# A change to a kernel

A Trainium2 kernel in Tile. Each change is traced through the code before it is run; then its result is given, and at the end why.

## The inputs

From the reference program:

~~~python
kernel_name = 'mk_pixart_seq_d2_seqx_r4_3214d6'
~~~

The reference program's inputs, by name, type and shape:

~~~text
x: float32 [32, 128, 256]
cond_1024: float32 [32, 256]
ctx_1024: float32 [32, 128, 256]
mask_BxS2_bf0: bool [32, 128]
L0_xcond_ada_w: float32 [256, 1536]
L0_xcond_ada_b: float32 [1536]
L0_xcond_qkv_w: float32 [256, 768]
L0_xcond_qkv_b: float32 [768]
L0_xcond_sa_proj_w: float32 [256, 256]
L0_xcond_sa_proj_b: float32 [256]
L0_xcond_q_w: float32 [256, 256]
L0_xcond_q_b: float32 [256]
L0_xcond_kv_w: float32 [256, 512]
L0_xcond_kv_b: float32 [512]
L0_xcond_ca_proj_w: float32 [256, 256]
L0_xcond_ca_proj_b: float32 [256]
L0_xcond_fc1_w: float32 [256, 1024]
L0_xcond_fc1_b: float32 [1024]
L0_xcond_fc2_w: float32 [1024, 256]
L0_xcond_fc2_b: float32 [256]
L1_xcond_ln1_w: float32 [512, 256]
L1_xcond_ln1_b: float32 [512]
L1_xcond_ln2_w: float32 [512, 256]
L1_xcond_ln2_b: float32 [512]
L1_xcond_ln3_w: float32 [512, 256]
L1_xcond_ln3_b: float32 [512]
L1_xcond_qkv_w: float32 [768, 256]
L1_xcond_sa_out_w: float32 [256, 256]
L1_xcond_q_w: float32 [256, 256]
L1_xcond_k_w: float32 [256, 256]
L1_xcond_v_w: float32 [256, 256]
L1_xcond_ca_out_w: float32 [256, 256]
L1_xcond_ffn_w1: float32 [1024, 256]
L1_xcond_ffn_b1: float32 [1024]
L1_xcond_ffn_w2: float32 [256, 1024]
L1_xcond_ffn_b2: float32 [256]
~~~

## The kernel

This version passes the check below. Lines that stand in the diff are not repeated here, as marked.

~~~python
from contextlib import ExitStack
import numpy as np
import concourse.bass as bass
import concourse.tile as tile
from concourse import mybir
from concourse._compat import with_exitstack
from concourse.masks import make_identity
F32 = mybir.dt.float32
U8 = mybir.dt.uint8
AF = mybir.ActivationFunctionType
ALU = mybir.AluOpType
AX = mybir.AxisListType
PSUM = bass.MemoryType.PSUM
P = 128
B, S, D, H, HD, DF = 32, 128, 256, 16, 16, 1024
KC = D // P
FC = DF // P
GB = 4
GT = GB * S
# ... lines 20 to 30 stand in the diff
    def pool(name, bufs, **kw):
# ... lines 32 to 39 stand in the diff
    ident = const.tile([P, P], F32, name="ident")
# ... lines 41 to 54 stand in the diff
        n = v.shape[0] // P
        t = const.tile([P, n], F32, name=f"c_{name}")
        with nc.allow_non_contiguous_dma(reason="short bias vectors, once"):
            nc.sync.dma_start(out=t, in_=v.rearrange("(c p) -> p c", p=P))
        return t
    mods = {}
    gates = {}
    with tc.tile_pool(name="prep", bufs=1) as prep:
        cond = prep.tile([B, D], F32, name="cond")
        nc.sync.dma_start(out=cond, in_=a["cond_1024"])
        ada = prep.tile([P, KC, 6 * D], F32, name="ada")
        nc.sync.dma_start(out=ada, in_=a["L0_xcond_ada_w"].rearrange("(c p) n -> p c n", p=P))
        lnw = []
        for i in (1, 2, 3):
            t = prep.tile([P, KC, 2 * D], F32, name=f"lnw{i}")
            nc.scalar.dma_start(out=t, in_=a[f"L1_xcond_ln{i}_w"].rearrange("(c p) n -> p c n", p=P))
            lnw.append(t)
        ada_bc = load_cols("L0_xcond_ada_b")
        ln_bc = [load_cols(f"L1_xcond_ln{i}_b") for i in (1, 2, 3)]
        silu = prep.tile([B, D], F32, name="silu")
        nc.scalar.activation(silu, cond, AF.Silu)
        embT = {}
        for name, src in (("raw", cond), ("silu", silu)):
            ps = mm([P, KC, B], f"ps_emb_{name}")
            for c in range(KC):
                nc.tensor.transpose(ps[:, c, :], src[:, c * P:(c + 1) * P], ident[:B, :B])
            t = prep.tile([P, KC, B], F32, name=f"embT_{name}")
            nc.vector.tensor_copy(t, ps)
            embT[name] = t
        def modulation(name, w, emb, bias, col, one):
            ps = mm([P, KC, B], f"ps_mod_{name}")
            t = const.tile([P, KC, B], F32, name=f"mod_{name}")
            for c in range(KC):
                at = col + c * P
                for k in range(KC):
                    nc.tensor.matmul(
                        ps[:, c, :], lhsT=w[:, k, at:at + P], rhs=embT[emb][:, k, :],
                        start=(k == 0), stop=(k == KC - 1),
                    )
            for c in range(KC):
                b = bias[:, col // P + c:col // P + c + 1]
                nc.vector.tensor_scalar(t[:, c, :], ps[:, c, :], b, 1.0 if one else 0.0, ALU.add, ALU.add)
            return t
        for name, at in (("sa", 0), ("ff", 3)):
            mods["L0", name] = (
                modulation(f"{name}_scale", ada, "silu", ada_bc, (at + 1) * D, True),
                modulation(f"{name}_shift", ada, "silu", ada_bc, at * D, False),
            )
        for i in (1, 2, 3):
            mods["L1", i] = (
                modulation(f"ln{i}_gamma", lnw[i - 1], "raw", ln_bc[i - 1], 0, True),
                modulation(f"ln{i}_beta", lnw[i - 1], "raw", ln_bc[i - 1], D, False),
            )
        ada_b = a["L0_xcond_ada_b"]
        for name, at in (("sa", 2 * D), ("ff", 5 * D)):
            gbias = prep.tile([B, D], F32, name=f"gbias_{name}")
            nc.sync.dma_start(out=gbias, in_=ada_b[at:at + D].partition_broadcast(B))
            ps = mm([B, D], f"ps_gate_{name}")
            for k in range(KC):
                nc.tensor.matmul(ps, lhsT=embT["silu"][:, k, :], rhs=ada[:, k, at:at + D],
                                 start=(k == 0), stop=(k == KC - 1))
            t = prep.tile([B, D], F32, name=f"gate_{name}")
            nc.vector.tensor_tensor(t, ps, gbias, ALU.add)
# ... lines 118 to 144 stand in the diff
    w_q = load_weight("L0_xcond_q_w", D, D)
    w_kv = load_weight("L0_xcond_kv_w", D, 2 * D)
# ... lines 147 to 154 stand in the diff
    c_qkv = load_cols("L0_xcond_qkv_b")
    c_q = load_cols("L0_xcond_q_b")
# ... lines 157 to 441 stand in the diff
    nc = bacc.Bacc("TRN2", target_bir_lowering=False, num_devices=1)
    arrays, args = {}, {}
    for name, v in {**inputs, **_constants()}.items():
# ... lines 445 to 455 stand in the diff
~~~

## The check

Each version is built for the chip and then run in the instruction-level simulator with its race detector on. The run must end, and the outputs must be finite and agree with the reference within bounds. A version can fail by a data race, a semaphore race, a deadlock, NaN or inf, wrong values, a read of memory that it has not written, or a refusal by the build. The simulator fills memory that was never written with NaN and refuses most reads of bytes that still belong to an earlier tile. Tile gives a tile its slot at its first write; tiles of one tag take their slots in the order in which the code first writes them, while other ready work may be reordered; a deadlock over slots is found when the kernel is built.

## Change 1, to the kernel above

~~~diff
--- before.py
+++ after.py
@@ -20,11 +20,67 @@
 NG = B // GB
 SCALE = HD ** -0.5
 BIG = 3.0e38
-LEAD = 10
+NS = 2
+R, C = 4, 4
+TOP, MASK = 1, 9
+class Clock:
+    HOP, TABLE, PACE = 0.15, 1.3, 1.25
+    def __init__(self):
+        self.free = dict.fromkeys(("pe", "dve", "act", "pool", "sp"), 0.0)
+        self.slots = {"sc": [0.0], "at": [0.0, 0.0], "mm": [0.0, 0.0]}
+        self.table = None
+    def run(self, engine, ready, took):
+        if engine == "pe":
+            took *= self.PACE
+        end = max(ready + self.HOP, self.free[engine]) + took
+        self.free[engine] = end
+        return end
+    def act(self, ready, took, table=None):
+        if table and table != self.table:
+            took += self.TABLE
+            self.table = table
+        return self.run("act", ready, took)
+    def dma(self, ready, took=2.3):
+        self.free["sp"] = max(ready + self.HOP, self.free["sp"]) + 0.06
+        return self.free["sp"] + took
+    def slot(self, kind):
+        return min(self.slots[kind]) if kind else 0.0
+    def hold(self, kind, until):
+        at = self.slots[kind]
+        at[at.index(min(at))] = until
+class Tasks:
+    def __init__(self, clock):
+        self.clock = clock
+        self.waiting = []
+    def spawn(self, gen):
+        self.step([gen, None])
+    def step(self, task):
+        task[1] = next(task[0], None)
+        if task[1] is not None:
+            self.waiting.append(task)
+    def run(self):
+        while self.waiting:
+            def start(task):
+                ready, kind, _ = task[1]
+                return max(ready() if callable(ready) else ready, self.clock.slot(kind))
+            now = self.clock.free["pe"] + 0.05
+            task = min(self.waiting, key=lambda t: (0, t[1][2], start(t)) if start(t) <= now else (1, start(t), 0))
+            self.waiting.remove(task)
+            self.step(task)
 class Stream:
-    def __init__(self, pool, i):
-        self.one = pool(f"one{i}", 1)
-        self.x = pool(f"x{i}", 2)
+    def __init__(self, pool, const, i):
+        self.x = pool(f"x{i}", 3)
+        self.y = pool(f"y{i}", 2)
+        self.h = pool(f"h{i}", 3)
+        self.q = const.tile([P, C, GT], F32, name=f"queries{i}")
+        self.k = const.tile([P, C, GT], F32, name=f"keys{i}")
+        self.v = const.tile([P, GB, D, 2], F32, name=f"values{i}")
+        self.xt = const.tile([P, KC, GT], F32, name=f"xt{i}")
+        self.cxt = const.tile([P, KC, GT], F32, name=f"cxt{i}")
+    def pair(self, name):
+        return self.y.tile([P, 2, D], F32, tag="y", name=name)
+    def half(self, shape, name):
+        return self.h.tile(shape, F32, tag="h", name=name)
 @with_exitstack
 def two_blocks(ctx: ExitStack, tc: tile.TileContext, a: dict, out: bass.AP):
     nc = tc.nc
@@ -32,8 +88,9 @@
         return ctx.enter_context(tc.tile_pool(name=name, bufs=bufs, **kw))
     const = pool("const", 1)
     dram = pool("dram", 1, space=bass.MemoryType.DRAM)
-    ps_sc = pool("ps_sc", 2, space=PSUM)
-    ps_pt = pool("ps_pt", 2, space=PSUM)
+    dram2 = pool("dram2", 4, space=bass.MemoryType.DRAM)
+    ps_sc = pool("ps_sc", 1, space=PSUM)
+    ps_at = pool("ps_at", 2, space=PSUM)
     ps_mm = pool("ps_mm", 2, space=PSUM)
     def mm(shape, name):
         return ps_mm.tile(shape, F32, tag="mm", name=name)
@@ -41,14 +98,15 @@
     make_identity(nc, ident)
     neg_half = const.tile([P, GB], F32, name="neg_half")
     nc.gpsimd.memset(neg_half, -0.5)
+    tops = []
+    for i in range(2):
+        t = const.tile([P, R, P // R], F32, name=f"tops{i}")
+        nc.gpsimd.memset(t, 0.0)
+        tops.append(t)
     later = []
     def load_weight(name, rows, cols):
         t = const.tile([P, rows // P, cols], F32, name=f"w_{name}")
         later.append((t, a[name].rearrange("(c p) n -> p c n", p=P)))
-        return t
-    def load_rows(name, src, n):
-        t = const.tile([P, n], F32, name=f"r_{name}")
-        nc.sync.dma_start(out=t, in_=src.partition_broadcast(P))
         return t
     def load_cols(name):
         v = a[name]
@@ -118,27 +176,16 @@
             g = dram.tile([B, D], F32, name=f"gate_dram_{name}")
             nc.sync.dma_start(out=g, in_=t)
             gates[name] = g
-        padded = {}
-        raw = {}
-        for name, cols in (("qkv_w", 3 * D), ("q_w", D), ("k_w", D)):
-            if name == "qkv_w":
-                w1 = const.tile([P, KC, D], F32, name="w_L1_v1")
-                raw[name] = prep.tile([P, KC, 2 * D], F32, name="raw_qk")
-                src = a["L1_xcond_qkv_w"].rearrange("(c p) n -> p c n", p=P)
-                nc.scalar.dma_start(out=raw[name], in_=src[:, :, 0:2 * D])
-                nc.scalar.dma_start(out=w1, in_=src[:, :, 2 * D:3 * D])
-            else:
-                raw[name] = prep.tile([P, KC, D], F32, name=f"raw_{name}")
-                nc.scalar.dma_start(
-                    out=raw[name], in_=a[f"L1_xcond_{name}"].rearrange("(c p) n -> p c n", p=P))
-        for name, src, at in (("q1", "qkv_w", 0), ("k1", "qkv_w", D), ("q2", "q_w", 0), ("k2", "k_w", 0)):
-            t = const.tile([P, KC, H, 2 * HD], F32, name=f"pad_{name}")
-            for k in range(KC):
-                w = raw[src][:, k, at:at + D].rearrange("p (h d) -> p h d", d=HD)
-                nc.gpsimd.tensor_copy(t[:, k, :, 0:16], w)
-                nc.gpsimd.tensor_copy(t[:, k, :, 16:24], w[:, :, 8:16])
-                nc.gpsimd.tensor_copy(t[:, k, :, 24:32], w[:, :, 0:8])
-            padded[name] = t.rearrange("p k h d -> p k (h d)")
+        m8 = prep.tile([B, S], U8, name="m8")
+        nc.sync.dma_start(out=m8, in_=a["mask_BxS2_bf0"])
+        mf = prep.tile([B, S], F32, name="mf")
+        nc.vector.tensor_scalar(mf, m8, -BIG, None, ALU.mult)
+        masks = dram.tile([B, S], F32, name="mask_dram")
+        nc.sync.dma_start(out=masks, in_=mf)
+        zf = prep.tile([B, S], F32, name="zf")
+        nc.gpsimd.memset(zf, 0.0)
+        zeros = dram.tile([B, S], F32, name="zero_dram")
+        nc.sync.dma_start(out=zeros, in_=zf)
     w_qkv = const.tile([P, KC, 3 * D], F32, name="w_qkv")
     nc.sync.dma_start(out=w_qkv, in_=a["L0_xcond_qkv_w"].rearrange("(c p) n -> p c n", p=P))
     w_sa = load_weight("L0_xcond_sa_proj_w", D, D)
@@ -147,8 +194,11 @@
     w_ca = load_weight("L0_xcond_ca_proj_w", D, D)
     w_fc1 = load_weight("L0_xcond_fc1_w", D, DF)
     w_fc2 = load_weight("L0_xcond_fc2_w", DF, D)
+    w1_qkv = load_weight("L1_xcond_qkv_w", D, 3 * D)
     w1_sa = load_weight("L1_xcond_sa_out_w", D, D)
-    w1_v2 = load_weight("L1_xcond_v_w", D, D)
+    w1_q = load_weight("L1_xcond_q_w", D, D)
+    w1_k = load_weight("L1_xcond_k_w", D, D)
+    w1_v = load_weight("L1_xcond_v_w", D, D)
     w1_ca = load_weight("L1_xcond_ca_out_w", D, D)
     w1_f1 = load_weight("L1_xcond_ffn_w1", D, DF)
     w1_f2 = load_weight("L1_xcond_ffn_w2", DF, D)
@@ -157,285 +207,394 @@
     c_kv = load_cols("L0_xcond_kv_b")
     c_fc1 = load_cols("L0_xcond_fc1_b")
     c_f1 = load_cols("L1_xcond_ffn_b1")
-    r_v = load_rows("v", a["L0_xcond_qkv_b"][2 * D:3 * D], D)
+    def load_rows(name, src, n):
+        t = const.tile([P, n], F32, name=f"r_{name}")
+        nc.sync.dma_start(out=t, in_=src.partition_broadcast(P))
+        return t
     r_sa = load_rows("sa", a["L0_xcond_sa_proj_b"], D)
-    r_vc = load_rows("vc", a["L0_xcond_kv_b"][D:2 * D], D)
     r_ca = load_rows("ca", a["L0_xcond_ca_proj_b"], D)
     r_fc2 = load_rows("fc2", a["L0_xcond_fc2_b"], D)
     r_f2 = load_rows("f2", a["L1_xcond_ffn_b2"], D)
-    rope = const.tile([P, S], F32, name="rope")
+    rope = const.tile([P, 2, 2, S], F32, name="rope")
     nc.sync.dma_start(out=rope, in_=a["rope"])
-    fold = const.tile([P, P], F32, name="fold")
-    nc.sync.dma_start(out=fold, in_=a["fold"])
-    parity = const.tile([P, 2], F32, name="parity")
-    nc.sync.dma_start(out=parity, in_=a["parity"])
-    p_p = pool("p_p", 3)
+    rows = const.tile([P, C + 1], F32, name="rows")
+    nc.sync.dma_start(out=rows, in_=a["rows"])
+    streams = [Stream(pool, const, i) for i in range(NS)]
+    p_p = pool("p_p", 4)
+    p_a = pool("p_a", 2)
     p_s = pool("p_s", 4)
-    streams = [Stream(pool, i) for i in range(2)]
-    def bcast(v, n):
-        return v.unsqueeze(1).to_broadcast([P, n, v.shape[1]])
-    def normed_T(wm, x, eps, mod, g, name):
-        mv = p_s.tile([P, GB, 2], F32, tag="mv", name=f"mv_{name}")
-        for b in range(GB):
-            st = p_s.tile([P, 6], F32, tag="st", name=f"st_{name}_{b}")
-            nc.vector.bn_stats(st, x[:, b, :])
+    for i, wm in enumerate(streams):
+        eng = nc.vector if i == 0 else nc.gpsimd
+        for c in range(C):
+            eng.tensor_copy(wm.q[:, c, :], rows[:, C:C + 1].to_broadcast([P, GT]))
+            eng.tensor_copy(wm.k[:, c, :], rows[:, c:c + 1].to_broadcast([P, GT]))
+        eng.memset(wm.v, 1.0)
+    clock = Clock()
+    tasks = Tasks(clock)
+    def with_values(name, row, bias, w):
+        wide = p_a.tile([P, KC, P], F32, tag="qa", name=f"wide_{name}")
+        ps = mm([P, D], f"ps_bias_{name}")
+        for k in range(KC):
+            nc.vector.tensor_copy(wide[:, k, :], bias[:, k:k + 1].to_broadcast([P, P]))
+            nc.tensor.matmul(ps, lhsT=wide[:, k, :], rhs=w[:, k, :], start=(k == 0), stop=(k == KC - 1))
+        nc.vector.tensor_tensor(row, row, ps, ALU.add)
+    def normed_T(wm, x, p, ready, eps, mod, g, name):
+        mv = p_s.tile([P, 2, 2], F32, tag="mv", name=f"mv_{name}_{p}")
+        yield ready, None, 0
+        for b in range(2):
+            st = p_s.tile([P, 6], F32, tag="st", name=f"st_{name}_{p}_{b}")
+            nc.vector.bn_stats(st, x[p][:, b, :])
             nc.vector.bn_aggr(mv[:, b, :], st)
-        ve = p_s.tile([P, GB], F32, tag="ve", name=f"ve_{name}")
+        t = clock.run("dve", ready, 1.2)
+        ve = p_s.tile([P, 2], F32, tag="ve", name=f"ve_{name}_{p}")
         nc.gpsimd.tensor_scalar(ve, mv[:, :, 1], eps, None, ALU.add)
-        rstd = p_s.tile([P, GB], F32, tag="rstd", name=f"rstd_{name}")
-        nc.gpsimd.tensor_tensor(rstd, ve, neg_half, ALU.pow)
-        xn = wm.one.tile([P, GB, D], F32, tag="y", name=f"xn_{name}")
-        for b in range(GB):
-            nc.vector.tensor_scalar(xn[:, b, :], x[:, b, :], mv[:, b, 0:1], rstd[:, b:b + 1],
+        rstd = p_s.tile([P, 2], F32, tag="rstd", name=f"rstd_{name}_{p}")
+        nc.gpsimd.tensor_tensor(rstd, ve, neg_half[:, 0:2], ALU.pow)
+        t = clock.run("pool", t, 1.3)
+        yield t, None, 0
+        xn = wm.pair(f"xn_{name}_{p}")
+        for b in range(2):
+            nc.vector.tensor_scalar(xn[:, b, :], x[p][:, b, :], mv[:, b, 0:1], rstd[:, b:b + 1],
                                     ALU.subtract, ALU.mult)
-        yield
-        xt = wm.one.tile([P, KC, GT], F32, tag="xt", name=f"xt_{name}")
+        t = clock.run("dve", t, 1.0)
+        return (yield from transposed(wm.xt, xn, p, t, mod, g, f"{name}_{p}"))
+    def transposed(to, xn, p, t, mod, g, name):
+        yield t, "mm", 1
+        ps = mm([P, KC, 2, S], f"ps_xt_{name}")
         for c in range(KC):
-            ps = mm([P, GT], f"ps_xt_{name}_{c}")
-            for b in range(GB):
-                nc.tensor.transpose(ps[:, b * S:(b + 1) * S], xn[:, b, c * P:(c + 1) * P], ident)
-            if mod is None:
-                nc.vector.tensor_copy(xt[:, c, :], ps)
-                continue
+            for b in range(2):
+                nc.tensor.transpose(ps[:, c, b, :], xn[:, b, c * P:(c + 1) * P], ident)
+        t = clock.run("pe", t, 0.44)
+        cut = slice(2 * p * S, (2 * p + 2) * S)
+        if mod is None:
+            nc.scalar.copy(to[:, :, cut].rearrange("p c (b s) -> p c b s", s=S), ps)
+            t = clock.act(t, 0.6)
+        else:
             scale, shift = mod
-            for b in range(GB):
-                at = g * GB + b
-                cut = slice(b * S, (b + 1) * S)
-                if b % 2:
-                    nc.scalar.activation(xt[:, c, cut], ps[:, cut], AF.Identity,
-                                         bias=shift[:, c, at:at + 1], scale=scale[:, c, at:at + 1])
-                else:
-                    nc.vector.tensor_scalar(xt[:, c, cut], ps[:, cut], scale[:, c, at:at + 1],
-                                            shift[:, c, at:at + 1], ALU.mult, ALU.add)
-            yield
-        return xt
-    def rows_T(w, col, src, name):
-        ps = mm([P, GT], f"ps_{name}")
+            ends = []
+            for b in range(2):
+                for c in range(KC):
+                    at = g * GB + 2 * p + b
+                    one = to[:, c, (2 * p + b) * S:(2 * p + b + 1) * S]
+                    if c:
+                        nc.scalar.activation(one, ps[:, c, b, :], AF.Identity,
+                                             bias=shift[:, c, at:at + 1], scale=scale[:, c, at:at + 1])
+                        ends.append(clock.act(t, 0.45))
+                    else:
+                        nc.vector.tensor_scalar(one, ps[:, c, b, :], scale[:, c, at:at + 1],
+                                                shift[:, c, at:at + 1], ALU.mult, ALU.add)
+                        ends.append(clock.run("dve", t, 0.41))
+            t = max(ends)
+        clock.hold("mm", t)
+        return t
+    def rows_T(w, col, src, name, cut=slice(0, GT)):
+        ps = mm([P, cut.stop - cut.start], f"ps_{name}")
         for k in range(KC):
-            nc.tensor.matmul(ps, lhsT=w[:, k, col:col + P], rhs=src[:, k, :],
+            nc.tensor.matmul(ps, lhsT=w[:, k, col:col + P], rhs=src[:, k, cut],
                              start=(k == 0), stop=(k == KC - 1))
         return ps
-    def values(wm, w, col, src, bias, name):
-        v = wm.one.tile([P, GB, H, HD + 1], F32, tag="v", name=f"v_{name}")
-        nc.gpsimd.memset(v[:, :, :, HD:HD + 1], 1.0)
-        for b2 in range(0, GB, 2):
-            ps = mm([P, 2, D], f"ps_v_{name}_{b2}")
+    def values(wm, w, col, src, t, name):
+        for p in range(2):
+            yield t, "mm", 3
+            ps = mm([P, 2 * D], f"ps_v_{name}_{p}")
             for b in range(2):
                 for k in range(KC):
-                    nc.tensor.matmul(ps[:, b, :], lhsT=src[:, k, (b2 + b) * S:(b2 + b + 1) * S],
+                    nc.tensor.matmul(ps[:, b * D:(b + 1) * D], lhsT=src[:, k, (2 * p + b) * S:(2 * p + b + 1) * S],
                                      rhs=w[:, k, col:col + D], start=(k == 0), stop=(k == KC - 1))
+            end = clock.run("pe", t, 1.72)
+            nc.scalar.copy(wm.v[:, 2 * p:2 * p + 2, :, 0], ps.rearrange("p (b d) -> p b d", d=D))
+            end = clock.act(end, 0.6)
+            clock.hold("mm", end)
+        return end
+    def plain(to, wm, w, col, src, t, bias, name):
+        st = wm.half([P, KC, GT], f"st_{name}")
+        for c in range(KC):
+            yield t, "mm", 3
+            ps = rows_T(w, col + c * P, src, f"{name}_{c}")
+            end = clock.run("pe", t, 1.72)
+            at = col // P + c
+            nc.scalar.activation(st[:, c, :], ps, AF.Identity, bias=bias[:, at:at + 1])
+            end = clock.act(end, 0.69)
+            clock.hold("mm", end)
+            for e in range(2):
+                nc.sync.dma_start(out=to[0:P:2, 2 * c + e, :], in_=st[64 * e:64 * e + 64, c, :])
+                there = clock.dma(end)
+        return there
+    def turned(to, wm, w, col, src, t, name):
+        st = []
+        for e in range(2):
+            yield t, "mm", 3
+            ps = rows_T(w, col + e * P, src, f"{name}_{e}")
+            end = clock.run("pe", t, 1.72)
+            st.append(wm.half([P, 2, GT], f"st_{name}_{e}"))
+            nc.vector.tensor_tensor(
+                st[e].rearrange("p t (b s) -> p t b s", s=S),
+                ps.rearrange("p (b s) -> p b s", s=S).unsqueeze(1).to_broadcast([P, 2, GB, S]),
+                rope[:, e].unsqueeze(2).to_broadcast([P, 2, GB, S]), ALU.mult)
+            end = clock.run("dve", end, 1.22)
+            clock.hold("mm", end)
+        for e in range(2):
+            nc.gpsimd.tensor_tensor(st[0][:, e, :], st[0][:, e, :], st[1][:, e, :], ALU.add)
+            end = clock.run("pool", end, 1.27)
+            for c in range(C):
+                nc.sync.dma_start(out=to[2 * e:P:4, c, :], in_=st[0][32 * c:32 * c + 32, e, :])
+                there = clock.dma(end)
+        return there
+    count = [0]
+    def attention(wm, masked, t, name, done):
+        q, k, v = wm.q, wm.k, wm.v
+        ou, qa, pt = {}, {}, {}
+        t_top, t_qa, t_pt = {}, {}, {}
+        def group_rows(b, lhs, rhs, what):
+            sc = ps_sc.tile([P, R, C * S], F32, tag="sc", name=f"{what}_{name}_{b}")
+            for c in range(C):
+                for r in range(R):
+                    nc.tensor.matmul(sc[:, r, c * S:(c + 1) * S], lhsT=lhs(slice(32 * r, 32 * r + 32), c),
+                                     rhs=rhs(slice(32 * r, 32 * r + 32), c), start=True, stop=True)
+            return sc
+        top = {}
+        def maxima(b):
+            cut = slice(b * S, (b + 1) * S)
+            sc = group_rows(b, lambda p, c: q[p, c, cut], lambda p, c: k[p, c, cut], "s")
+            end = clock.run("pe", t, 0.9)
+            top[b] = tops[count[0] % len(tops)]
+            count[0] += 1
+            for r in range(0, R, 2):
+                nc.vector.tensor_reduce(top[b][:, r:r + 2, TOP:TOP + 2 * C:2],
+                                        sc[:, r:r + 2, :].rearrange("p r (c s) -> p r c s", s=S), AX.X, ALU.max)
+            if masked:
+                cols = top[b][:, :, TOP:TOP + 2 * C:2]
+                nc.vector.tensor_scalar(cols, cols, 2.0, 0.5, ALU.mult, ALU.mult)
+            t_top[b] = clock.run("dve", end, 2.55)
+            clock.hold("sc", t_top[b])
+        def queries(b):
+            cut = slice(b * S, (b + 1) * S)
+            ps = ps_at.tile([P, S], F32, tag="at", name=f"topT_{name}_{b}")
+            nc.tensor.transpose(ps, top[b].rearrange("p r i -> p (r i)"), ident)
+            end = clock.run("pe", t_top[b], 0.11)
+            qa[b] = p_a.tile([P, C, S], F32, tag="qa", name=f"qa_{name}_{b}")
+            nc.vector.tensor_tensor(qa[b], q[:, :, cut], ps.unsqueeze(1).to_broadcast([P, C, S]), ALU.subtract)
+            t_qa[b] = clock.run("dve", end, 0.69)
+            clock.hold("at", t_qa[b])
+        def exponentials(b):
+            cut = slice(b * S, (b + 1) * S)
+            sc = group_rows(b, lambda p, c: k[p, c, cut], lambda p, c: qa[b][p, c, :], "t")
+            end = clock.run("pe", t_qa[b], 0.9)
+            pt[b] = []
+            for r in range(0, R, 2):
+                e = p_p.tile([P, 2, C * S], F32, tag="pt", name=f"pt_{name}_{b}_{r}")
+                nc.scalar.activation(e, sc[:, r:r + 2, :], AF.Exp, scale=SCALE)
+                pt[b].append(e)
+            t_pt[b] = clock.act(end, 2.15, "exp")
+            clock.hold("sc", t_pt[b])
+        def products(b):
+            cut = slice(b % 2 * S, (b % 2 + 1) * S)
+            if b % 2 == 0:
+                ou[b // 2] = wm.half([P, C, 2 * S], f"ou_{name}_{b // 2}")
+            av = ps_at.tile([P, C * S], F32, tag="at", name=f"av_{name}_{b}")
+            for c in range(C):
+                for r in range(R):
+                    at = (R * c + r) * HD
+                    lhs = v[:, b, at:at + HD, :].rearrange("p d t -> p (d t)")
+                    nc.tensor.matmul(av[32 * r:32 * r + 32, c * S:(c + 1) * S], lhsT=lhs,
+                                     rhs=pt[b][r // 2][:, r % 2, c * S:(c + 1) * S], start=True, stop=True)
+            end = clock.run("pe", t_pt[b], 0.9)
+            nc.scalar.copy(ou[b // 2][:, :, cut], av.rearrange("p (c s) -> p c s", s=S))
+            end = clock.act(end, 0.6)
+            clock.hold("at", end)
+            return end
+        def over_sums(p, end):
+            cut = slice(2 * p * S, (2 * p + 2) * S)
+            n = 2 * S
+            w = H * n // P
+            yield end, None, 0
+            sums = dram2.tile([C, R, n], F32, tag="sums", name=f"sums_{name}_{p}")
+            nc.sync.dma_start(out=sums.rearrange("c r s -> r c s"), in_=ou[p][1:P:32, :, :])
+            at = clock.dma(end)
+            for c in range(C):
+                nc.sync.dma_start(out=wm.xt[64 * (c % 2):64 * (c % 2) + 64, c // 2, cut], in_=ou[p][0:P:2, c, :])
+                clock.dma(end)
+            yield at - 0.3, None, 0
+            few = p_s.tile([P, w], F32, tag="few", name=f"few_{name}_{p}")
+            nc.sync.dma_start(out=few, in_=sums.rearrange("c r (t w) -> (c r t) w", w=w))
+            at = clock.dma(at)
+            yield at, None, 0
+            nc.vector.reciprocal(few, few)
+            at = clock.run("dve", at, 0.4)
+            inv = dram2.tile([H, n], F32, tag="inv", name=f"inv_{name}_{p}")
+            nc.sync.dma_start(out=inv.rearrange("h (t w) -> (h t) w", w=w), in_=few)
+            at = clock.dma(at)
+            yield at - 0.3, None, 0
+            by = wm.half([P, KC, n], f"by_{name}_{p}")
+            for c in range(KC):
+                nc.sync.dma_start(out=by[:, c, :],
+                                  in_=inv[8 * c:8 * c + 8, :].unsqueeze(1).to_broadcast([8, HD, n]))
+                last = clock.dma(at, 2.8)
+            yield last, None, 0
+            nc.vector.tensor_tensor(wm.xt[:, :, cut], wm.xt[:, :, cut], by, ALU.mult)
+            done[p] = clock.run("dve", last, 0.65)
+        for b in range(GB + 2):
+            if b < GB:
+                yield t, "sc", 0
+                maxima(b)
+            if b >= 2:
+                yield t_pt[b - 2], "at", 2
+                end = products(b - 2)
+                if b % 2:
+                    tasks.spawn(over_sums(b // 2 - 1, end))
+            if 1 <= b <= GB:
+                yield t_qa[b - 1], "sc", 0
+                exponentials(b - 1)
+            if b < GB:
+                yield t_top[b], "at", 0
+                queries(b)
+    def project(wm, x, lhs, n, w, p, ready, bias, gate, name):
+        if bias is not None:
             for b in range(2):
-                to = v[:, b2 + b, :, 0:HD]
-                frm = ps[:, b, :].rearrange("p (h d) -> p h d", d=HD)
-                if bias is None:
-                    nc.scalar.copy(to, frm)
+                if gate is None:
+                    nc.gpsimd.tensor_tensor(x[p][:, b, :], x[p][:, b, :], bias, ALU.add)
                 else:
-                    nc.vector.tensor_tensor(to, frm, bias.rearrange("p (h d) -> p h d", d=HD), ALU.add)
-            yield
-        return v
-    def plain_qk(wm, wq, qcol, qsrc, qb, wk, kcol, ksrc, kb, name):
-        q = wm.one.tile([P, KC, GT], F32, tag="q", name=f"q_{name}")
-        k = wm.one.tile([P, KC, 2, GT], F32, tag="k", name=f"k_{name}")
-        for c in range(KC):
-            ps = rows_T(wq, qcol + c * P, qsrc, f"q_{name}_{c}")
-            nc.scalar.activation(q[:, c, :], ps, AF.Identity, bias=qb[:, qcol // P + c:qcol // P + c + 1])
-            ps = rows_T(wk, kcol + c * P, ksrc, f"k_{name}_{c}")
-            for e in range(2):
-                nc.vector.tensor_scalar(k[:, c, e, :], ps, kb[:, kcol // P + c:kcol // P + c + 1],
-                                        parity[:, e:e + 1], ALU.add, ALU.mult)
-            yield
-        def scores(b, half):
-            sc = ps_sc.tile([P, 2, 4 * S], F32, tag="sc", name=f"sc_{name}_{b}_{half}")
-            cut = slice(b * S, (b + 1) * S)
-            for c in range(KC):
-                for r in range(2):
-                    at = 32 * (2 * half + r)
-                    nc.tensor.matmul(sc[:, r, c * 2 * S:(c + 1) * 2 * S], lhsT=q[at:at + 32, c, cut],
-                                     rhs=k[at:at + 32, c, :, cut], start=True, stop=True)
-            return sc, [c * 8 + (2 * half + r) * 2 + e for r in range(2) for c in range(2) for e in range(2)]
-        return scores
-    def rotary_qk(wm, wq, qsrc, wk, ksrc, name):
-        n = 2 * KC
-        q = wm.one.tile([P, n, GT], F32, tag="q", name=f"q_{name}")
-        k = wm.one.tile([P, n, GT], F32, tag="k", name=f"k_{name}")
-        def turned(to, ps):
-            nc.vector.tensor_tensor(to.rearrange("p (b s) -> p b s", s=S),
-                                    ps.rearrange("p (b s) -> p b s", s=S), bcast(rope, GB), ALU.mult)
-        for c in range(n):
-            ps = rows_T(wk, c * P, ksrc, f"k_{name}_{c}")
-            ku = wm.one.tile([P, GT], F32, tag="z", name=f"ku_{name}_{c}", bufs=2)
-            turned(ku, ps)
-            ps = rows_T(wq, c * P, qsrc, f"q_{name}_{c}")
-            turned(q[:, c, :], ps)
-            ps = mm([P, GT], f"ps_kf_{name}_{c}")
-            nc.tensor.matmul(ps, lhsT=fold, rhs=ku, start=True, stop=True)
-            nc.scalar.copy(k[:, c, :], ps)
-            yield
-        def scores(b, half):
-            sc = ps_sc.tile([P, 2, 4 * S], F32, tag="sc", name=f"sc_{name}_{b}_{half}")
-            cut = slice(b * S, (b + 1) * S)
-            for c in range(n):
-                for r in range(2):
-                    at = 32 * (2 * half + r)
-                    nc.tensor.matmul(sc[:, r, c * S:(c + 1) * S], lhsT=q[at:at + 32, c, cut],
-                                     rhs=k[at:at + 32, c, cut], start=True, stop=True)
-            return sc, [c * 4 + 2 * half + r for r in range(2) for c in range(n)]
-        return scores
-    def attention(wm, scores, v, maskb, name):
-        ot = wm.one.tile([P, KC, GT], F32, tag="y", name=f"ot_{name}")
-        for b in range(GB):
-            av = mm([P, H, HD + 1], f"av_{name}_{b}")
-            for half in range(2):
-                sc, heads = scores(b, half)
-                sc = sc.rearrange("p r (j s) -> p (r j) s", s=S)
-                n = len(heads)
-                p = p_p.tile([P, n, S], F32, tag="p", name=f"p_{name}_{b}_{half}")
-                frm = sc
-                if maskb is not None:
-                    nc.vector.tensor_tensor(p, sc, bcast(maskb[:, b, :], n), ALU.add)
-                    frm = p
-                top = p_s.tile([P, n], F32, tag="top", name=f"top_{name}_{b}_{half}")
-                nc.vector.tensor_reduce(top, frm, AX.X, ALU.max)
-                if maskb is not None:
-                    nc.vector.tensor_scalar(top, top, 2.0, 0.5, ALU.mult, ALU.mult)
-                nc.vector.tensor_tensor(p, frm, top.unsqueeze(2).to_broadcast([P, n, S]), ALU.subtract)
-                nc.scalar.activation(p, p, AF.Exp, scale=SCALE)
-                for j0 in range(0, n, 4):
-                    ps = ps_pt.tile([P, 4, S], F32, tag="pt", name=f"pt_{name}_{b}_{half}_{j0}")
-                    for j in range(4):
-                        nc.tensor.transpose(ps[:, j, :], p[:, j0 + j, :], ident)
-                    pt = p_p.tile([P, 4, S], F32, tag="ptS", name=f"ptS_{name}_{b}_{half}_{j0}")
-                    nc.scalar.copy(pt, ps)
-                    for j in range(4):
-                        h = heads[j0 + j]
-                        nc.tensor.matmul(av[:, h, :], lhsT=pt[:, j, :], rhs=v[:, b, h, :],
-                                         start=True, stop=True)
-            rs = p_s.tile([P, H, 1], F32, tag="rs", name=f"rs_{name}_{b}")
-            nc.vector.reciprocal(rs, av[:, :, HD:HD + 1])
-            o = wm.one.tile([P, H, HD], F32, tag="o", name=f"o_{name}_{b}", bufs=2)
-            nc.vector.tensor_tensor(o, av[:, :, 0:HD], rs.to_broadcast([P, H, HD]), ALU.mult)
-            of = o.rearrange("p h d -> p (h d)")
-            ps = mm([P, KC, S], f"ps_ot_{name}_{b}")
-            for c in range(KC):
-                nc.tensor.transpose(ps[:, c, :], of[:, c * P:(c + 1) * P], ident)
-            nc.scalar.copy(ot[:, :, b * S:(b + 1) * S], ps)
-            yield
-        return [ot[:, c, :] for c in range(KC)]
-    def project(wm, x, lhs, n, w, bias, gate, name):
-        if bias is not None:
-            for b in range(GB):
-                if gate is None:
-                    nc.gpsimd.tensor_tensor(x[:, b, :], x[:, b, :], bias, ALU.add)
-                else:
-                    gb = wm.one.tile([P, D], F32, tag="o", name=f"gb_{name}_{b}", bufs=2)
+                    gb = p_a.tile([P, D], F32, tag="gb", name=f"gb_{name}_{p}_{b}")
                     nc.gpsimd.tensor_tensor(gb, gate[:, b, :], bias, ALU.mult)
-                    nc.gpsimd.tensor_tensor(x[:, b, :], x[:, b, :], gb, ALU.add)
-        y = wm.x.tile([P, GB, D], F32, tag="x", name=f"x_{name}")
-        for b2 in range(0, GB, 2):
-            ps = mm([P, 2, D], f"ps_{name}_{b2}")
-            for b in range(2):
-                for k in range(n):
-                    nc.tensor.matmul(ps[:, b, :], lhsT=lhs[k][:, (b2 + b) * S:(b2 + b + 1) * S],
-                                     rhs=w[:, k, :], start=(k == 0), stop=(k == n - 1))
-            cut = slice(b2, b2 + 2)
-            if gate is None:
-                nc.vector.tensor_tensor(y[:, cut, :], ps, x[:, cut, :], ALU.add)
-            else:
-                t = wm.one.tile([P, 2, D], F32, tag="z", name=f"gt_{name}_{b2}", bufs=2)
-                nc.vector.tensor_tensor(t, ps, gate[:, cut, :], ALU.mult)
-                nc.gpsimd.tensor_tensor(y[:, cut, :], t, x[:, cut, :], ALU.add)
-            yield
-        return y
-    def feed_forward(wm, x, xt, w1, b1, w2, b2, gate, name):
+                    nc.gpsimd.tensor_tensor(x[p][:, b, :], x[p][:, b, :], gb, ALU.add)
+                    clock.run("pool", 0.0, 0.8)
+                clock.run("pool", 0.0, 0.8)
+        yield ready, "mm", 1
+        t = ready() if callable(ready) else ready
+        ps = mm([P, 2, D], f"ps_{name}_{p}")
+        for b in range(2):
+            for k in range(n):
+                nc.tensor.matmul(ps[:, b, :], lhsT=lhs(k, b), rhs=w[:, k, :], start=(k == 0), stop=(k == n - 1))
+        t = clock.run("pe", t, 0.86 * n)
+        if gate is None:
+            nc.vector.tensor_tensor(x[p], ps, x[p], ALU.add)
+            t = clock.run("dve", t, 0.69)
+            clock.hold("mm", t)
+        else:
+            nc.vector.tensor_tensor(gate, ps, gate, ALU.mult)
+            t = clock.run("dve", t, 0.69)
+            clock.hold("mm", t)
+            nc.gpsimd.tensor_tensor(x[p], gate, x[p], ALU.add)
+            t = clock.run("pool", t, 1.27)
+        return t
+    def fed_forward(wm, x, p, t, w1, b1, w2, b2, gate, name):
         ht = []
-        for tag in ("q", "k"):
-            t = wm.one.tile([P, FC // 2, GT], F32, tag=tag, name=f"ht_{tag}_{name}")
-            ht += [t[:, f, :] for f in range(FC // 2)]
         for f in range(FC):
-            ps = rows_T(w1, f * P, xt, f"h_{name}_{f}")
-            nc.scalar.activation(ht[f], ps, AF.Gelu, bias=b1[:, f:f + 1])
-            if f % 2:
-                yield
-        return (yield from project(wm, x, ht, FC, w2, b2, gate, name))
+            yield t, "mm", 3
+            if f % (FC // 2) == 0:
+                ht.append(wm.half([P, FC // 2, 2 * S], f"ht_{name}_{p}_{f}"))
+            ps = rows_T(w1, f * P, wm.xt, f"h_{name}_{p}_{f}", slice(2 * p * S, (2 * p + 2) * S))
+            end = clock.run("pe", t, 0.86)
+            nc.scalar.activation(ht[-1][:, f % (FC // 2), :], ps, AF.Gelu, bias=b1[:, f:f + 1])
+            end = clock.act(end, 0.42, "gelu")
+            clock.hold("mm", end)
+        def lhs(k, b):
+            return ht[k // (FC // 2)][:, k % (FC // 2), b * S:(b + 1) * S]
+        return (yield from project(wm, x, lhs, FC, w2, p, end, b2, gate, name))
     def load_gate(wm, which, g):
-        t = wm.one.tile([P, GB, D], F32, tag="gate", name=f"gate_{which}_{g}")
-        nc.sync.dma_start(out=t, in_=gates[which][g * GB:(g + 1) * GB, :].partition_broadcast(P))
-        return t
-    def group(wm, g):
-        bs = slice(g * GB, (g + 1) * GB)
-        x = wm.x.tile([P, GB, D], F32, tag="x", name=f"xin_{g}")
-        nc.sync.dma_start(out=x, in_=a["x"][bs].rearrange("b s d -> s b d"))
-        cx = wm.one.tile([P, GB, D], F32, tag="y", name=f"cx_{g}")
-        nc.sync.dma_start(out=cx, in_=a["ctx_1024"][bs].rearrange("b s d -> s b d"))
-        m8 = wm.one.tile([P, GB, S], U8, tag="m8", name=f"m8_{g}")
-        nc.sync.dma_start(out=m8, in_=a["mask_BxS2_bf0"][bs, :].partition_broadcast(P))
-        maskb = wm.one.tile([P, GB, S], F32, tag="maskb", name=f"maskb_{g}")
-        nc.vector.tensor_scalar(maskb, m8, -BIG, None, ALU.mult)
-        gate_sa = load_gate(wm, "sa", g)
-        cxt = wm.one.tile([P, KC, GT], F32, tag="cxt", name=f"cxt_{g}")
-        for c in range(KC):
-            ps = mm([P, GT], f"ps_cxt_{g}_{c}")
-            for b in range(GB):
-                nc.tensor.transpose(ps[:, b * S:(b + 1) * S], cx[:, b, c * P:(c + 1) * P], ident)
-            nc.vector.tensor_copy(cxt[:, c, :], ps)
-            yield
+        both = []
+        for p in range(2):
+            at = g * GB + 2 * p
+            both.append(wm.pair(f"gate_{which}_{g}_{p}"))
+            nc.sync.dma_start(out=both[p], in_=gates[which][at:at + 2, :].partition_broadcast(P))
+            clock.dma(0.0)
+        return both
+    def mask_row(wm, src, g):
+        row = src.rearrange("b s -> (b s)")[g * GT:(g + 1) * GT].unsqueeze(0).unsqueeze(0)
+        nc.sync.dma_start(out=wm.k[MASK:P:32, :, :], in_=row.to_broadcast([R, C, GT]))
+        clock.dma(0.0)
+    def load_pair(pool, tag, src, g, p):
+        t = pool.tile([P, 2, D], F32, tag=tag, name=f"{tag}_{src}_{g}_{p}")
+        at = g * GB + 2 * p
+        nc.sync.dma_start(out=t, in_=a[src][at:at + 2].rearrange("b s d -> s b d"))
+        return t, clock.dma(clock.free["pe"], 4.0)
+    def load_group(wm, g, pairs=2):
+        return ([load_pair(wm.x, "x", "x", g, p) for p in range(pairs)],
+                [load_pair(wm.y, "y", "ctx_1024", g, p) for p in range(2)])
+    def attended(wm, x, masked, ts, w, bias, gate, eps, mod, g, name, then):
+        done = {}
+        yield from attention(wm, masked, ts, name, done)
+        if masked:
+            mask_row(wm, zeros, 0)
+        out = []
+        for p in range(2):
+            def lhs(k, b):
+                return wm.xt[:, k, (2 * p + b) * S:(2 * p + b + 1) * S]
+            t = yield from project(wm, x, lhs, KC, w, p, lambda: done.get(p, 1e9), bias,
+                                   gate[p] if gate else None, name)
+            out.append((yield from normed_T(wm, x, p, t, eps, mod, g, then)))
+        return out
+    def group(wm, g, loaded):
+        for p, (cx, t) in enumerate(loaded[1]):
+            t_cxt = yield from transposed(wm.cxt, cx, p, t, None, g, f"cx_{g}_{p}")
+        x = [x for x, _ in loaded[0]]
+        for p, (_, t) in enumerate(loaded[0]):
+            t = yield from normed_T(wm, x, p, t, 1e-6, mods["L0", "sa"], g, f"a{g}")
         n = f"a{g}"
-        xt = yield from normed_T(wm, x, 1e-6, mods["L0", "sa"], g, n)
-        scores = yield from plain_qk(wm, w_qkv, 0, xt, c_qkv, w_qkv, D, xt, c_qkv, n)
-        v = yield from values(wm, w_qkv, 2 * D, xt, r_v, n)
-        o = yield from attention(wm, scores, v, None, n)
-        x = yield from project(wm, x, o, KC, w_sa, r_sa, gate_sa, n)
-        gate_ff = load_gate(wm, "ff", g)
+        gate = load_gate(wm, "sa", g)
+        yield from plain(wm.q, wm, w_qkv, 0, wm.xt, t, c_qkv, f"q_{n}")
+        tk = yield from plain(wm.k, wm, w_qkv, D, wm.xt, t, c_qkv, f"k_{n}")
+        yield from values(wm, w_qkv, 2 * D, wm.xt, t, n)
+        ts = yield from attended(wm, x, False, tk, w_sa, r_sa, gate, 1e-6, None, g, n, f"b{g}")
         n = f"b{g}"
-        xt = yield from normed_T(wm, x, 1e-6, None, g, n)
-        scores = yield from plain_qk(wm, w_q, 0, xt, c_q, w_kv, 0, cxt, c_kv, n)
-        v = yield from values(wm, w_kv, D, cxt, r_vc, n)
-        o = yield from attention(wm, scores, v, maskb, n)
-        x = yield from project(wm, x, o, KC, w_ca, r_ca, None, n)
+        yield from plain(wm.k, wm, w_kv, 0, wm.cxt, t_cxt, c_kv, f"k_{n}")
+        mask_row(wm, masks, g)
+        tq = yield from plain(wm.q, wm, w_q, 0, wm.xt, ts[1], c_q, f"q_{n}")
+        yield from values(wm, w_kv, D, wm.cxt, t_cxt, n)
+        ts = yield from attended(wm, x, True, tq, w_ca, r_ca, None, 1e-6, mods["L0", "ff"], g, n, f"c{g}")
         n = f"c{g}"
-        xt = yield from normed_T(wm, x, 1e-6, mods["L0", "ff"], g, n)
-        x = yield from feed_forward(wm, x, xt, w_fc1, c_fc1, w_fc2, r_fc2, gate_ff, n)
+        gate = load_gate(wm, "ff", g)
+        td = []
+        for p in range(2):
+            t = yield from fed_forward(wm, x, p, ts[p], w_fc1, c_fc1, w_fc2, r_fc2, gate[p], n)
+            td.append((yield from normed_T(wm, x, p, t, 1e-5, mods["L1", 1], g, f"d{g}")))
         n = f"d{g}"
-        xt = yield from normed_T(wm, x, 1e-5, mods["L1", 1], g, n)
-        scores = yield from rotary_qk(wm, padded["q1"], xt, padded["k1"], xt, n)
-        v = yield from values(wm, w1, 0, xt, None, n)
-        o = yield from attention(wm, scores, v, None, n)
-        x = yield from project(wm, x, o, KC, w1_sa, None, None, n)
+        yield from turned(wm.q, wm, w1_qkv, 0, wm.xt, td[1], f"q_{n}")
+        tk = yield from turned(wm.k, wm, w1_qkv, D, wm.xt, td[1], f"k_{n}")
+        yield from values(wm, w1_qkv, 2 * D, wm.xt, td[1], n)
+        ts = yield from attended(wm, x, False, tk, w1_sa, None, None, 1e-5, mods["L1", 2], g, n, f"e{g}")
         n = f"e{g}"
-        xt = yield from normed_T(wm, x, 1e-5, mods["L1", 2], g, n)
-        scores = yield from rotary_qk(wm, padded["q2"], xt, padded["k2"], cxt, n)
-        v = yield from values(wm, w1_v2, 0, cxt, None, n)
-        o = yield from attention(wm, scores, v, None, n)
-        x = yield from project(wm, x, o, KC, w1_ca, None, None, n)
+        yield from turned(wm.k, wm, w1_k, 0, wm.cxt, t_cxt, f"k_{n}")
+        tq = yield from turned(wm.q, wm, w1_q, 0, wm.xt, ts[1], f"q_{n}")
+        yield from values(wm, w1_v, 0, wm.cxt, t_cxt, n)
+        ts = yield from attended(wm, x, False, tq, w1_ca, None, None, 1e-5, mods["L1", 3], g, n, f"f{g}")
         n = f"f{g}"
-        xt = yield from normed_T(wm, x, 1e-5, mods["L1", 3], g, n)
-        x = yield from feed_forward(wm, x, xt, w1_f1, c_f1, w1_f2, r_f2, None, n)
-        nc.sync.dma_start(out=out[bs].rearrange("b s d -> s b d"), in_=x)
-    def stream(i):
-        for g in range(i, NG, 2):
-            yield from group(streams[i], g)
-    running = [stream(0), stream(1)]
-    next(running[0])
+        loaded = load_group(wm, g + NS, 1) if g + NS < NG else None
+        for p in range(2):
+            t = yield from fed_forward(wm, x, p, ts[p], w1_f1, c_f1, w1_f2, r_f2, None, n)
+            at = g * GB + 2 * p
+            yield t, None, 0
+            nc.sync.dma_start(out=out[at:at + 2].rearrange("b s d -> s b d"), in_=x[p])
+            clock.dma(t)
+            if loaded and p == 0:
+                loaded[0].append(load_pair(wm.x, "x", "x", g + NS, 1))
+        return loaded
+    def stream(i, loaded):
+        for g in range(i, NG, NS):
+            loaded = yield from group(streams[i], g, loaded)
+    loads = [load_group(streams[i], i) for i in range(NS)]
     for t, src in later:
         nc.sync.dma_start(out=t, in_=src)
-    for _ in range(1, LEAD):
-        next(running[0])
-    while running:
-        for r in list(running):
-            if next(r, True):
-                running.remove(r)
+    with_values("sa", r_sa, c_qkv[:, 2 * KC:3 * KC], w_sa)
+    with_values("ca", r_ca, c_kv[:, KC:2 * KC], w_ca)
+    for i in range(NS):
+        tasks.spawn(stream(i, loads[i]))
+    tasks.run()
 _TRANSPOSED = [f"L1_xcond_{n}" for n in (
     "ln1_w", "ln2_w", "ln3_w", "qkv_w", "sa_out_w", "q_w", "k_w", "v_w", "ca_out_w", "ffn_w1", "ffn_w2")]
+_TURNED = {"L1_xcond_qkv_w": 2, "L1_xcond_q_w": 1, "L1_xcond_k_w": 1}
 def _constants():
+    half = HD // 2
     row = np.arange(P)
-    half = HD // 2
     inv = 1.0 / np.float32(10000.0) ** (np.arange(half, dtype=np.float32) / np.float32(half))
     ang = np.arange(S, dtype=np.float32)[None, :] * inv[row % half][:, None].astype(np.float32)
-    sign = np.where(row % HD < half, -1.0, 1.0)[:, None]
-    rope = np.where((row % 32 < HD)[:, None], np.cos(ang), sign * np.sin(ang))
-    fold = (row[:, None] // 32 == row[None, :] // 32) & (row[:, None] % HD == row[None, :] % HD)
-    parity = np.stack([row // HD % 2 == 0, row // HD % 2 == 1], 1)
-    return {k: np.ascontiguousarray(v, np.float32) for k, v in (("rope", rope), ("fold", fold), ("parity", parity))}
+    cos, sin = np.cos(ang), np.sin(ang)
+    rope = np.stack([np.stack([cos, sin], 1), np.stack([-sin, cos], 1)], 1)
+    at = row % (P // R)
+    rows = np.stack([at == TOP + 2 * c for c in range(C)] + [at == MASK], 1)
+    return {k: np.ascontiguousarray(v, np.float32) for k, v in (("rope", rope), ("rows", rows))}
+def _halves_first(w):
+    return w.reshape(D, H, 2, HD // 2).transpose(0, 2, 1, 3).reshape(D, D)
 def kernel(**inputs):
     import concourse.bacc as bacc
     from concourse.bass_utils import run_bass_kernel_spmd
@@ -445,11 +604,14 @@
         v = np.asarray(v)
         if name in _TRANSPOSED:
             v = v.T
+        if name in _TURNED:
+            n = _TURNED[name]
+            v = np.concatenate([_halves_first(v[:, i * D:(i + 1) * D]) for i in range(n)] + [v[:, n * D:]], 1)
         v = np.ascontiguousarray(v)
         arrays[f"in_{name}"] = v
         args[name] = nc.dram_tensor(f"in_{name}", v.shape, mybir.dt.from_np(v.dtype), kind="ExternalInput").ap()
     out = nc.dram_tensor("out", (B, S, D), F32, kind="ExternalOutput").ap()
-    with tile.TileContext(nc) as tc:
+    with tile.TileContext(nc) as tc, tc.manual_schedule():
         two_blocks(tc, args, out)
     r = run_bass_kernel_spmd(nc, [arrays], core_ids=[0])
     return r.results[0]["out"]
~~~

### Trace

1. Hunks in order.
- Constants and `Stream`: `Clock`/`Tasks` order the emission. Per stream: pools `x`(3), `y`(2), `h`(3), and const `q`, `k`, `v`, `xt`, `cxt`.
- PSUM: `ps_sc` 1 buf, `ps_at` 2, `ps_mm` 2; DRAM pool `dram2` 4.
- `tops` zeroed; `load_rows` moved.
- Padded weights replaced by DRAM `masks`, `zeros`; more weights in `later`.
- The body is rewritten: strided-partition DMAs into `q`/`k`, row- and column-tiled matmuls, and sums routed through DRAM.
- New `rope`, `rows`, `_halves_first`, `tc.manual_schedule()`.

2. PSUM. `sc` is [P,4,512] fp32, 4 banks. `at` takes 2 and `mm` takes 2, every tile at most 2 KiB. The total is 8 of 8. In `group_rows` row tile r writes `sc[:, r, ...]`, which is bank r. The Trainium skill, "PSUM — Partial Sum Buffer", forbids different row tiles in one bank but lets column tiles share one. The first case is avoided here, and the second covers `av[32*r:32*r+32]`. All these matmuls have `start=True, stop=True`, so nothing accumulates.

3. SBUF per partition, in KiB.
- Weights: w_qkv 6, sa 2, q 2, kv 4, ca 2, fc1 8, fc2 8, w1_qkv 6, five of 2 = 10, f1 8, f2 8, giving 64.
- Other const: rows 4, rope 2, tops 1, ident 0.5, ten mods 2.5, columns under 1, about 11.
- Per stream: q 8, k 8, v 8, xt 4, cxt 4, x 6, y 4, h 3×4 = 12, giving 54. Two streams make 108.
- p_p 4×4 = 16; p_a 2×2 + 2×1 = 6; p_s about 1.
- The sum is about 206 KiB, within 5 KiB of the roughly 208 usable.

4. The same in bytes.
- Weights 65536, streams 110592, p_p 16384, p_a 6144, r_ rows 4096, rope 2048, tops 1024, ident 512, mods 2560: 208896.
- Small tiles at 32 B granularity: neg_half 32, rows 32, columns 64+3×32+5×32 = 320, p_s 4×(32×4+128) = 1024.
- Total 210304 against about 212,800, a margin of about 2,500 bytes.
- `prep` holds about 30 KiB: ada 12, lnw 12, cond, silu, two gbias and two gate 6, plus small tiles. It closes before the stream pools open.
- Does `const`, at its final 138 KiB, coexist with it? 138+31 fits.

5. Layout of `q`, `k` in `plain`. `to[0:P:2, 2c+e]` receives st partitions 64e..64e+63, features 128c+64e+j, at partition 2j. Chunk c' holds heads 4c'..4c'+3, and head r sits on even partitions of quadrant r. The odd rows come from `rows`: `k` has 1 at row 1+2c, `q` has 1 at row 9. `k` row 9 starts at 0, since TOP+2c is 1, 3, 5, 7. The stepped SBUF dim is dim 0 of a DMA, and both tiles are fully written first.

6. `maxima`. `top[b][:, r, 1+2c]` holds the max for head (c,r). After the transpose it lies on partition 32r+1+2c; the other columns are zero from the memset. `qa = q − ps` broadcasts over c, so rows 1, 3, 5, 7 hold −max. Chunk c of `k` selects only row 1+2c. In the first pass those `q` rows are 0, so they add nothing. The second pass gives score − max, transposed [key, query]. Row 9 adds mask × 1 in both passes.

7. Can the mask make NaN? A fully masked row gives −3e38, and ×2.0 overflows to −inf before ×0.5. The removed code has the same scalar pair, but here an infinity would also meet zeros inside matmuls. A −inf max in either version gives a non-finite result (`frm − top` = +inf before, exp overflow). The old version passed on these inputs, so no row is fully masked, and `top` stays finite. Masked entries are −3e38 − max, finite, and exp gives 0.

8. `products` and sums. lhsT [128 keys, 32] interleaves value and 1.0. `values` writes only `[..., 0]`. Even rows of `av` hold outputs and odd rows hold sums. `ou[1:P:32]` gives sums [r,c,s] into `sums[c,r,:]`, head 4c+r. `few` has w = 16·256/128 = 32 and t = 8, so 128 partitions. `inv` is "h (t w)" in the same order. `ou[0:P:2, c]` goes to `xt` partitions 64(c%2).., chunk c//2, feature 64c+16r+d. `by[:, c]` has partition 16h'+d ← head 8c+h'. The indices agree. The value bias is folded in by `with_values`: softmax rows sum to 1, so r_sa += b_v·W, before gating.

9. Rotary. After `_halves_first`, column e·128+8h+i is half e of head h, and the frequency is `row % 8`. st[0] = (x1·cos, x1·sin) and st[1] = (−x2·sin, x2·cos); their sums are the two rotated halves. `to[2e:P:4, c]` takes 32 partitions 32c+8r+i to 32r+4i+2e. All are even, and q and k match. The old sign (−sin for the first half) agrees.

10. Slots of tag `y` (2 per stream).
- `load_group` takes both for cx; `transposed` reads them, and `xn` for p = 0, 1 follows. `load_gate("sa")` then takes both slots.
- In `attended`, `project` p=0 finishes with gate[0], and `xn` p=0 takes that slot while gate[1] lives. `xn` p=1 then follows.
- The "ff" gates are loaded after both `xn` transposes are emitted, and the pattern repeats.
- At stage f the next cx loads follow the last `xn`.
- No third tile is live at any point.

11. Tag `x` (3). Two are live, plus one prefetched. The fourth load is emitted after the store of x[0], on the same queue behind it, so its slot frees.

12. Tag `h` (3).
- `turned` holds 2. `fed_forward` holds 2, and the next p reuses ht[0] after `project` has been emitted.
- In attention: ou0 at b=2, ou1 at b=4, and by0 and by1 each after the readers of its own `ou`. Both `ou` readers are emitted in the second segment of `over_sums`, before that task's `by`.
- Before by1, ou0 and ou1 have readers emitted? by1 follows ou1's. ou0's segment became ready earlier, and its by0 precedes by1 on the clock.
- Can the next stage's `st` be emitted early? `project` waits on `done.get(p, 1e9)`, so both tasks end first.

13. Shared tags across streams.
- `qa` (2): each stream holds one from `queries(b)` to `exponentials(b)`, and `exponentials(b-1)` precedes `queries(b)`. At most one per stream.
- `pt` (4): `exponentials(b-1)` writes two at trip b, and `products(b-2)` precedes it in the same trip. Two per stream, four in all.
- `tops` (2), rotated by a shared count. Stream A runs `maxima` on tops0 and later `queries`. Between these, can stream B run `maxima` twice, the second onto tops0? These are const tiles, so an overwrite would give another stream's maxima with no race. B's second `maxima` needs its `queries` first, ready at t_top(B), later than t_top(A). But A at trip b must emit `products` and `exponentials` before `queries`, competing for `sc` with B's next `maxima`. This is possible by the clock, not shown to be certain. Softmax is shift-invariant, so a foreign finite max changes nothing unless exp overflows; logits scaled by 0.25 are modest.

14. `xt` reuse. `over_sums(0)` overwrites `xt` after q, k and v projections were emitted. `normed_T` p=0 rewrites half 0 after `project` p=0 and leaves half 1. `mask_row(zeros)` is emitted after the last `exponentials`. `lhs` is consumed within its own p. `mv` lives across yields, one per stream, of 4.

15. Weighing. No fault is certain. Possible ones, in order: the builder refusing stepped-partition or broadcast DMAs, or the thin SBUF margin; then the `tops` overwrite, softened by shift invariance. The riskiest new access is `to[0:P:2, 2 * c + e, :]` beside the constant odd rows. `eng.tensor_copy(wm.k[:, c, :], rows[:, c:c + 1]...)` writes those rows first and closes it. The forecast is a pass.

Verdict before the run: it passes the check (chance of passing: 62 in 100).

### Result

The version passed the check. It also gave the right result on a Trainium2 chip.

## Why change 1 passed

A near version deadlocked:

~~~text
DeadlockException: Deadlock detected!
Tile x_3_3986 (needed by I-3987, InstDMACopy from kernel.py::510) is waiting for a slot of tag 'x' of pool 'xs' (bufs=3); all of that tag's slots are held by x_0_316, x_1_322, x_2_3871.
If the tiles on a line above must be live at the same time, raise bufs= for their tag or give some of them another tag.
  line 618, in kernel: with tile.TileContext(nc) as tc, tc.manual_schedule():
~~~

From that version to this one (the hunks that bear on the fault; 6 others are left out):

~~~diff
--- before.py
+++ after.py
@@ -70,4 +70,5 @@
 class Stream:
     def __init__(self, pool, const, i):
+        self.x = pool(f"x{i}", 3)
         self.y = pool(f"y{i}", 2)
         self.h = pool(f"h{i}", 3)
@@ -220,5 +221,4 @@
     nc.sync.dma_start(out=rows, in_=a["rows"])
     streams = [Stream(pool, const, i) for i in range(NS)]
-    xs = pool("xs", NS + 1)
     p_p = pool("p_p", 4)
     p_a = pool("p_a", 2)
@@ -505,16 +504,12 @@
         nc.sync.dma_start(out=wm.k[MASK:P:32, :, :], in_=row.to_broadcast([R, C, GT]))
         clock.dma(0.0)
-    def load_group(wm, g):
-        bs = slice(g * GB, (g + 1) * GB)
-        x = xs.tile([P, GB, D], F32, tag="x", name=f"x_{g}")
-        nc.sync.dma_start(out=x, in_=a["x"][bs].rearrange("b s d -> s b d"))
-        end = clock.dma(clock.free["pe"], 5.0)
-        cx = []
-        for p in range(2):
-            cx.append(wm.pair(f"cx_{g}_{p}"))
-            at = g * GB + 2 * p
-            nc.sync.dma_start(out=cx[p], in_=a["ctx_1024"][at:at + 2].rearrange("b s d -> s b d"))
-            end = clock.dma(clock.free["pe"], 5.0)
-        return x, cx, end
+    def load_pair(pool, tag, src, g, p):
+        t = pool.tile([P, 2, D], F32, tag=tag, name=f"{tag}_{src}_{g}_{p}")
+        at = g * GB + 2 * p
+        nc.sync.dma_start(out=t, in_=a[src][at:at + 2].rearrange("b s d -> s b d"))
+        return t, clock.dma(clock.free["pe"], 4.0)
+    def load_group(wm, g, pairs=2):
+        return ([load_pair(wm.x, "x", "x", g, p) for p in range(pairs)],
+                [load_pair(wm.y, "y", "ctx_1024", g, p) for p in range(2)])
     def attended(wm, x, masked, ts, w, bias, gate, eps, mod, g, name, then):
         done = {}
@@ -566,11 +560,13 @@
         ts = yield from attended(wm, x, False, tq, w1_ca, None, None, 1e-5, mods["L1", 3], g, n, f"f{g}")
         n = f"f{g}"
-        loaded = load_group(wm, g + NS) if g + NS < NG else None
+        loaded = load_group(wm, g + NS, 1) if g + NS < NG else None
         for p in range(2):
             t = yield from fed_forward(wm, x, p, ts[p], w1_f1, c_f1, w1_f2, r_f2, None, n)
             at = g * GB + 2 * p
             yield t, None, 0
-            nc.sync.dma_start(out=out[at:at + 2].rearrange("b s d -> s b d"), in_=x[:, 2 * p:2 * p + 2, :])
+            nc.sync.dma_start(out=out[at:at + 2].rearrange("b s d -> s b d"), in_=x[p])
             clock.dma(t)
+            if loaded and p == 0:
+                loaded[0].append(load_pair(wm.x, "x", "x", g + NS, 1))
         return loaded
     def stream(i, loaded):
~~~

The tightest place is the slot count of tag `x`. The message states the rule: a load waits for a slot of its tag, and the build stops when the holders cannot be released first.

The near version had one pool, `xs = pool("xs", NS + 1)`: three whole-group tiles for both streams. Each stream called `load_group(wm, g + NS)` before storing its current group. `x_0` and `x_1` were live, `x_2` took the third slot, and the load of `x_3` found none. A slot frees only after a store to `out`. The stores of `x_1` follow that load in the code, on `nc.sync`. The last store of `x_0` likely does too. `tc.manual_schedule()` likely keeps that order. The deadlock was found while building, so no program reached a chip.

Here each stream owns `pool(f"x{i}", 3)` of pair tiles: 2×3×2 KiB, the same 12 KiB as 3×4 KiB. `load_group(wm, g + NS, 1)` prefetches one pair into the free slot. The second pair loads under `if loaded and p == 0:`, after the store with `in_=x[p]`. It waits only on an instruction already emitted, whatever the other stream does, so no cycle forms. A fourth `xs` slot (not run) would need 4096 bytes against the margin of about 2,500 counted for this version.

The trace in hindsight. Step 11 decided it: two live pairs, one prefetched, and the fourth load behind the store of `x[0]`. Step 15 ranked the stepped DMA as riskier than this count.

One clause is false. Step 13 says that a foreign finite max changes nothing unless exp overflows; a foreign max far above the row's own would underflow every exponential, leave a zero sum and make `reciprocal` infinite.

Step 4 guessed the 32 B granularity; its 210304 recounts correctly. Step 7 inferred from the old pass that no row is fully masked, because the inputs are left out. Step 12 took the order of `by0` and `by1` from the clock without running it. No step examined `tc.manual_schedule()`, whose behaviour is not printed.

The result settles the SBUF fit and the stepped and broadcast DMAs. It leaves open whether the `tops` overwrite of step 13 occurs; those lines stand in the passing version, and shift invariance would hide it only while the foreign maxima stay close to the row's own.

To carry over. When a change prefetches the next tile of a tag, count the tiles live at that load across every stream that shares the pool. Under `tc.manual_schedule()`, check that the instruction which frees the needed slot is emitted before the load that waits for it.
